# A change to a kernel

A Trainium2 kernel in raw Bass. Each change is traced through the code before it is run; then its result is given, and at the end why.

## The inputs

From the reference program:

~~~python
kernel_name = 'mk_gnn_resnorm_d4_gnn_r64_02f18a'
~~~

The reference program's inputs, by name, type and shape:

~~~text
x: float32 [100000, 64]
src: int32 [50000]
dst: int32 [50000]
edge_attr_32: float32 [50000, 32]
edge_attr_64: float32 [50000, 64]
edge_type_10: int32 [50000]
L0_gnn_W1: float32 [64, 128]
L0_gnn_b1: float32 [128]
L0_gnn_W2: float32 [128, 64]
L0_gnn_b2: float32 [64]
L1_gnn_W_out: float32 [64, 64]
L1_gnn_b_out: float32 [64]
L1_gnn_attn_w: float32 [128]
L1_gnn_res_W: float32 [64, 64]
L1_gnn_res_b: float32 [64]
L2_gnn_relation_weight: float32 [10, 64, 64]
L2_gnn_res_fc_w: float32 [64, 64]
L2_gnn_res_fc2_w: float32 [64, 64]
L3_gnn_mW1: float32 [160, 128]
L3_gnn_mb1: float32 [128]
L3_gnn_mW2: float32 [128, 64]
L3_gnn_mb2: float32 [64]
L3_gnn_uW1: float32 [128, 128]
L3_gnn_ub1: float32 [128]
L3_gnn_uW2: float32 [128, 64]
L3_gnn_ub2: float32 [64]
~~~

## The kernel

This version passes the check below. Parts that the changes do not touch are left out, as marked.

~~~python
from contextlib import ExitStack
import concourse.bass as bass
from concourse import mybir
F32 = mybir.dt.float32
BF16 = mybir.dt.bfloat16
I32 = mybir.dt.int32
F16 = mybir.dt.float16
ALU = mybir.AluOpType
ACT = mybir.ActivationFunctionType
AX_X = mybir.AxisListType.X
P = 128
NODES = 100000
EDGES = 50000
D = 64
# ... lines 15 to 19 left out
SLOPE = 0.01
BLOCKS = 98
# ... lines 22 to 26 left out
EDGE_BLOCK = TILES * P
# ... lines 28 to 49 left out
    def done(self, n):
        return self.part(n, self.step)
# ... lines 52 to 58 left out
    def done(self, n):
        return self.of.part(n, self.k)
# ... lines 61 to 66 left out
    def done(self, n):
        return self.base[n % self.depth] + self.step * (n // self.depth + 1)
    def end_phase(self):
        self.base = [b + self.step * len(range(k, self.turns, self.depth)) for k, b in enumerate(self.base)]
class Signals:
# ... lines 72 to 74 left out
    def get(self, name, step=1, turns=BLOCKS):
        if name not in self.made:
            self.made[name] = Signal(self.ctx, self.nc, name)
        signal = self.made[name]
        signal.step, signal.turns = step, turns
        self.used.append(signal)
        return signal
# ... lines 82 to 103 left out
def over_turns(*stages):
    for turn in range(max(lag + blocks for _, lag, blocks in stages)):
        for stage, lag, blocks in stages:
            if 0 <= turn - lag < blocks:
                stage(turn - lag)
# ... lines 109 to 111 left out
def build(nc, ctx, ins, out):
    sig = Signals(ctx, nc)
    def sem(name):
        return ctx.enter_context(nc.semaphore(name))
    def sb(c, name, shape, dt=F32):
        return c.enter_context(nc.sbuf_tensor(f"{name}_{sig.phase}", shape, dt))
# ... lines 118 to 193 left out
    with ExitStack() as c:
# ... lines 195 to 205 left out
        same = [sb(c, f"same{k}", [BLOCKS, EDGE_BLOCK]) for k in range(2)]
# ... lines 207 to 293 left out
        with nc.Block() as block:
# ... lines 295 to 314 left out
            def _(dve):
# ... lines 316 to 510 left out
                for half in range(2):
                    k = slice(half * D, half * D + D)
                    vec.scalar_tensor_tensor(out=slope[k, :], in0=made_t[1][k, 0:D], scalar=SLOPE, in1=ident[k, k],
                                             op0=ALU.mult, op1=ALU.add).then_inc(*v.one())
                vec.tensor_scalar(bent_pair[:, :, :], cen_pair[:, :, 0:D], 1.0 - SLOPE, None, ALU.mult).then_inc(*v.one())
# ... lines 516 to 717 left out
    class Nodes:
        def __init__(self, c, layer, fed_by=None):
# ... lines 720 to 731 left out
            self.scale = sb(c, f"{tag}_scale", [P, 2, ROWS])
# ... lines 733 to 741 left out
            if layer == "update":
                self.whole = sb(c, "n_whole", [P, 2, ROWS, D])
                self.joined = sig.get("n_joined")
            if gcn:
                self.conv = sb(c, "n_conv", [P, 4, ROWS, D])
                self.wide = sb(c, "n_wide", [P, AHEAD, ROWS, W0])
                self.convolved, self.conv_copied, self.numbered = sig.get("n_convolved"), sig.get("n_conv_copied"), sig.get("n_numbered")
                self.widened = sig.get("n_widened")
# ... lines 750 to 753 left out
            self.turned, self.copied = (sig.get("n_turned"), sig.get("n_copied")) if fed_by is None else (sig.get("turned"), sig.get("copied"))
            if layer != "attention":
                self.projected, self.bent = sig.get("n_projected"), sig.get("n_bent")
            self.summed, self.squared = sig.get(f"{tag}_summed"), sig.get(f"{tag}_squared")
            self.powered, self.rooted = sig.get(f"{tag}_powered"), sig.get(f"{tag}_rooted")
            self.inverted, self.ready = sig.get(f"{tag}_inverted"), sig.get(f"{tag}_ready")
# ... lines 760 to 795 left out
        def turn(self, pe, n):
            if self.fed_by is None:
                pe.wait_ge(self.loaded[n], self.loaded.done(n))
                if n >= 1:
                    pe.wait_ge(self.copied[n - 1], self.copied.done(n - 1))
            else:
                pe.wait_ge(self.fed_by.ready[n], self.fed_by.ready.done(n))
                if n >= 1:
                    pe.wait_ge(self.copied[n - 1], self.copied.done(n - 1))
# ... lines 805 to 811 left out
        def project(self, pe, n):
            pe.wait_ge(self.copied[n], self.copied.done(n))
# ... lines 814 to 833 left out
        def sum_up(self, pe, n):
            if self.gcn:
                pe.wait_ge(self.conv_copied[n], self.conv_copied.done(n))
            elif self.layer == "attention":
                pe.wait_ge(self.copied[n], self.copied.done(n))
# ... lines 839 to 875 left out
            last.then_inc(self.summed[n], 1)
        def copy(self, act, n):
            act.wait_ge(self.turned[n], self.turned.done(n))
            if n >= 4:
                act.wait_ge(self.summed[n - 4], self.summed.done(n - 4))
            nc.scalar.activation(self.turned_s[:, n % 4, :], self.turned_t[:, :], ACT.Copy).then_inc(self.copied[n], 1)
        def widen(self, act, n):
# ... lines 883 to 885 left out
            nc.scalar.activation(self.wide[:, n % AHEAD, :, 0:D], self.rows[:, n % AHEAD], ACT.Copy).then_inc(self.widened[n], 1)
        def bend(self, act, n):
# ... lines 888 to 891 left out
            else:
                if n >= 2:
                    act.wait_ge(self.summed[n - 2], self.summed.done(n - 2))
            if self.mlp:
                nc.scalar.activation(self.hidden[:, n % 2], self.hidden_t[:, :, :], ACT.Relu,
                                     bias=(b1_col if self.gcn else u_b1)[:, 0:1]).then_inc(self.bent[n], 1)
            else:
                nc.scalar.activation(self.hidden[:, n % 2, :], self.hidden_t[:, :], ACT.Relu).then_inc(self.bent[n], 1)
        def squares(self, act, n):
            act.wait_ge(self.summed[n], self.summed.done(n))
            if n >= 2:
                act.wait_ge(self.powered[n - 2], self.powered.done(n - 2))
            nc.scalar.activation(self.square[:, n % 2].rearrange("p (g j) d -> p g j d", g=2), self.sums(n)[:, :, :, 0:D], ACT.Square,
                                 scale=0.125).then_inc(self.squared[n], 1)
        def join_rows(self, dve, n):
            dve.wait_ge(self.summed[n], self.summed.done(n))
# ... lines 908 to 912 left out
        def squares_joined(self, act, n):
# ... lines 914 to 916 left out
            nc.scalar.activation(self.square[:, n % 2], self.whole[:, n % 2], ACT.Square, scale=0.125).then_inc(self.squared[n], 1)
        def scale_joined(self, dve, n):
# ... lines 919 to 922 left out
            nc.vector.tensor_tensor(self.res[:, n % 4], self.whole[:, n % 2], over_width(self.scale[:, n % 2], P, ROWS, D),
# ... lines 924 to 939 left out
        def powers(self, dve, n):
# ... lines 941 to 944 left out
        def invert(self, dve, n):
# ... lines 946 to 948 left out
            nc.vector.reciprocal(self.scale[:, n % 2], self.deviation[:, n % 2]).then_inc(self.inverted[n], 1)
        def scale_rows(self, dve, n):
# ... lines 951 to 955 left out
            nc.vector.tensor_tensor(self.res[:, n % 4].rearrange("p (g j) d -> p g j d", g=2), self.sums(n),
                                    self.scale[:, n % 2].rearrange("p (g j) -> p g j", g=2).unsqueeze(3).to_broadcast([P, 2, 4, D]),
                                    ALU.mult).then_inc(self.ready[n], 1)
    def own_phase():
        with ExitStack() as c:
# ... lines 961 to 966 left out
            scaled_made, rooted_made = sig.get("scaled_made"), sig.get("rooted_made")
            scaled_out, rooted_out = sig.landing("scaled_out"), sig.landing("rooted_out")
            slots_set = sem("slots_set")
            with nc.Block() as block:
                @block.gpsimd
                def _(pool):
                    def gather(n):
# ... lines 974 to 988 left out
                    over_turns((gather, 0, BLOCKS))
                @block.sync
                def _(sp):
# ... lines 992 to 1005 left out
                    over_turns((store_fed, AHEAD + FED_LAG + 2, BLOCKS), (store, AHEAD + 4, BLOCKS), (store_own, AHEAD + 1, BLOCKS), (load, 0, BLOCKS),
# ... lines 1007 to 1013 left out
                def _(pe):
# ... lines 1015 to 1020 left out
                    def sum_up(n):
                        nodes.sum_up(pe, n)
                    def turn_fed(n):
                        fed.turn(pe, n)
                    def sum_fed(n):
                        fed.sum_up(pe, n)
                    over_turns((sum_up, 3, BLOCKS), (convolve, 2, BLOCKS), (project, 1, BLOCKS), (turn, 0, BLOCKS),
                               (sum_fed, FED_LAG + 1, BLOCKS), (turn_fed, FED_LAG, BLOCKS))
                @block.scalar
                def _(act):
# ... lines 1031 to 1047 left out
                    over_turns((squares, 3, BLOCKS), (roots, 3, BLOCKS), (bend, 1, BLOCKS), (copy, 0, BLOCKS), (widen, 0, BLOCKS),
                               (squares_fed, FED_LAG + 1, BLOCKS), (copy_fed, FED_LAG, BLOCKS), (roots_fed, FED_LAG + 1, BLOCKS))
                @block.vector
                def _(dve):
# ... lines 1052 to 1068 left out
                    def powers(n):
                        nodes.powers(dve, n)
# ... lines 1071 to 1074 left out
                    def powers_fed(n):
                        fed.powers(dve, n)
# ... lines 1077 to 1080 left out
                    over_turns((powers, 3, BLOCKS), (invert, 3, BLOCKS), (scale_rows, 3, BLOCKS), (copy_conv, 2, BLOCKS),
# ... lines 1082 to 1084 left out
    class SlotNorm:
        def __init__(self, c, width=D, eased=False, masked=True, stored=True, sums=2):
# ... lines 1087 to 1092 left out
            self.scale = sb(c, "s_scale", [P, 2, TILES])
            self.masked = sb(c, "s_masked", [P, 2, TILES])
            self.res = sb(c, "s_res", [P, 4, TILES, width])
            self.summed, self.squared = sig.get("s_summed"), sig.get("s_squared")
            self.powered, self.rooted = sig.get("s_powered"), sig.get("s_rooted")
            self.inverted, self.ready = sig.get("s_inverted"), sig.get("s_ready")
            if eased:
                self.eased_made = sig.get("s_eased")
            if masked:
                self.masked_made = sig.get("s_masked")
            if stored:
                self.stored = sig.landing("s_stored")
        def squares(self, act, n):
            act.wait_ge(self.summed[n], self.summed.done(n))
            if n >= 2:
                act.wait_ge(self.powered[n - 2], self.powered.done(n - 2))
            nc.scalar.activation(self.square[:, n % 2], self.sum_t[n % self.sums][:, :, 0:D], ACT.Square, scale=0.125).then_inc(self.squared[n], 1)
        def powers(self, dve, n):
# ... lines 1111 to 1127 left out
        def invert(self, dve, n):
# ... lines 1129 to 1131 left out
            nc.vector.reciprocal(self.scale[:, n % 2], self.deviation[:, n % 2]).then_inc(self.inverted[n], 1)
        def mask(self, dve, n, by):
# ... lines 1134 to 1136 left out
            nc.vector.tensor_tensor(self.masked[:, n % 2], self.scale[:, n % 2], by, ALU.mult).then_inc(self.masked_made[n], 1)
        def scale_rows(self, dve, n, masked=True, stored=None):
# ... lines 1139 to 1141 left out
            by = self.masked if masked else self.scale
# ... lines 1143 to 1164 left out
    def first_conv_phase():
        with ExitStack() as c:
# ... lines 1167 to 1172 left out
            scan = sb(c, "a_scan", [P, 2, EDGE_BLOCK])
# ... lines 1174 to 1183 left out
            scaled, index_kept, turned, scanned = sig.get("scaled"), sig.get("index_kept"), sig.get("turned"), sig.get("scanned")
            projected, bent, convolved = sig.get("projected"), sig.get("bent"), sig.get("convolved")
            conv_made, terms_made = sig.get("conv_made"), sig.get("terms_made")
            zeros_set = sem("a_zeros_set")
            with nc.Block() as block:
                @block.gpsimd
                def _(pool):
                    def gather(n):
# ... lines 1192 to 1206 left out
                    over_turns((gather, 0, BLOCKS))
                @block.sync
                def _(sp):
# ... lines 1210 to 1234 left out
                    over_turns((store_nodes, 7, BLOCKS), (store, 7, BLOCKS), (load, 0, BLOCKS), (load_nodes, 0, BLOCKS), (load_rooted, 3, BLOCKS),
# ... lines 1236 to 1241 left out
                def _(pe):
# ... lines 1243 to 1250 left out
                    def project(n):
# ... lines 1252 to 1256 left out
                        nc.tensor.matmul(hidden_t[:, :], w1_2[:, :], scan[:, n % 2, :], start=False, stop=True).then_inc(projected[n], 1)
# ... lines 1258 to 1268 left out
                    def sum_nodes(n):
                        nodes.sum_up(pe, n)
                    over_turns((sum_nodes, 2, BLOCKS), (convolve, 3, BLOCKS), (project_nodes, 1, BLOCKS), (turn, 1, BLOCKS),
                               (turn_nodes, 0, BLOCKS), (project, 2, BLOCKS))
                @block.scalar
                def _(act):
                    def bend(n):
# ... lines 1276 to 1278 left out
                        nc.scalar.activation(hidden[:, n % 2, :], hidden_t[:, :], ACT.Relu).then_inc(bent[n], 1)
# ... lines 1280 to 1287 left out
                    over_turns((bend, 3, BLOCKS), (squares_nodes, 2, BLOCKS), (roots_nodes, 2, BLOCKS), (bend_nodes, 1, BLOCKS),
                               (copy_nodes, 0, BLOCKS))
                @block.vector
                def _(dve):
# ... lines 1292 to 1294 left out
                    def scale(n):
# ... lines 1296 to 1302 left out
                    def sum_up(n):
# ... lines 1304 to 1309 left out
                        carry = scan[:, (n - 1) % 2, EDGE_BLOCK - 1:EDGE_BLOCK] if n else 0.0
                        nc.vector.tensor_tensor_scan(scan[:, n % 2, :], same[:, (n // GROUP) % 2, place_of(n)], rows_t[n % 2][:, :], carry,
# ... lines 1312 to 1324 left out
                    def powers_nodes(n):
                        nodes.powers(dve, n)
# ... lines 1327 to 1330 left out
                    over_turns((powers_nodes, 2, BLOCKS), (scale_conv, 3, BLOCKS), (add_terms, 3, BLOCKS), (invert_nodes, 2, BLOCKS),
                               (scale_nodes, 2, BLOCKS), (sum_up, 1, BLOCKS), (scale, 0, BLOCKS))
            sig.end_phase()
    def second_conv_phase():
        with ExitStack() as c:
# ... lines 1336 to 1340 left out
            scan = sb(c, "b_scan", [P, 2, EDGE_BLOCK])
# ... lines 1342 to 1345 left out
            turned, scanned = sig.get("turned"), sig.get("scanned")
# ... lines 1347 to 1349 left out
            with nc.Block() as block:
                @block.gpsimd
                def _(pool):
                    def gather(n):
# ... lines 1354 to 1367 left out
                    over_turns((gather, 0, BLOCKS))
                @block.sync
                def _(sp):
# ... lines 1371 to 1375 left out
                    def load_flags(g):
# ... lines 1377 to 1381 left out
                        if g >= 2:
                            sp.wait_ge(norm.summed[0], norm.summed.done(g * GROUP - GROUP - 1))
# ... lines 1384 to 1390 left out
                    over_turns((store_nodes, 8, BLOCKS), (store, 7, BLOCKS), (load, 0, BLOCKS), (load_nodes, 0, BLOCKS),
# ... lines 1392 to 1395 left out
                def _(pe):
# ... lines 1397 to 1404 left out
                    def add_up(n):
# ... lines 1406 to 1410 left out
                        for t in range(TILES):
# ... lines 1412 to 1414 left out
                            last = nc.tensor.matmul(to[:, t, :], scan[:, n % 2, k], cen2[:, :], start=False, stop=True,
                                                    skip_group_check=True)
                        last.then_inc(norm.summed[n], 1)
# ... lines 1418 to 1421 left out
                    def sum_nodes(n):
                        nodes.sum_up(pe, n)
                    over_turns((sum_nodes, 2, BLOCKS), (add_up, 2, BLOCKS), (project_nodes, 1, BLOCKS), (turn, 1, BLOCKS),
                               (turn_nodes, 0, BLOCKS))
                @block.scalar
                def _(act):
# ... lines 1428 to 1439 left out
                    over_turns((squares_nodes, 3, BLOCKS), (squares, 2, BLOCKS), (roots_nodes, 3, BLOCKS), (roots, 2, BLOCKS),
                               (bend_nodes, 1, BLOCKS), (copy_nodes, 0, BLOCKS))
                @block.vector
                def _(dve):
                    nc.vector.memset(root[:, :, :], 0.0).then_inc(zeros_set, 1)
                    def sum_up(n):
                        dve.wait_ge(turned[n], turned.done(n))
                        dve.wait_ge(flags_in[n // GROUP], flags_in.done(n // GROUP))
                        if n >= 2:
                            dve.wait_ge(norm.summed[n - 2], norm.summed.done(n - 2))
                        if n >= 1:
                            dve.wait_ge(scanned[n - 1], scanned.done(n - 1))
                        carry = scan[:, (n - 1) % 2, 0:1] if n else 0.0
                        nc.vector.tensor_tensor_scan(scan[:, n % 2, ::-1], same[:, (n // GROUP) % 2, place_of(block_of(n))][:, ::-1], rows_t[:, ::-1], carry,
                                                     ALU.mult, ALU.add).then_inc(scanned[n], 1)
                    def powers(n):
                        norm.powers(dve, n)
# ... lines 1457 to 1462 left out
                    def scale(n):
# ... lines 1464 to 1466 left out
                    def powers_nodes(n):
                        nodes.powers(dve, n)
# ... lines 1469 to 1472 left out
                    over_turns((powers_nodes, 3, BLOCKS), (join_nodes, 2, BLOCKS), (powers, 2, BLOCKS), (ease, 2, BLOCKS),
                               (invert_nodes, 3, BLOCKS), (scale_nodes, 3, BLOCKS), (invert, 2, BLOCKS), (mask, 2, BLOCKS),
                               (scale, 2, BLOCKS), (sum_up, 1, BLOCKS))
            sig.end_phase()
    class Softmax:
        def __init__(self, c, chunk, back, many_shares):
# ... lines 1479 to 1501 left out
            self.first_in, self.low_in = sig.get("f_first_in", 16 * (1 + n), 1), sig.landing("f_low_in", 2, 2, n)
            self.beta_out = sig.landing("f_beta_out", 1, 2, n)
            self.scored = sig.get("f_scored", 1, n)
            vector, tensor, scalar = sig.get("f_vector", V_STEPS, n), sig.get("f_tensor", 5, n), sig.get("f_scalar", 4, n)
            self.raised, self.peaks_run, self.entered, self.peaked = (Step(vector, k) for k in (1, 3, 4, 5))
            self.belows, self.falls, self.spans, self.fell, self.gaps = (Step(vector, k) for k in (6, 7, 8, 9, 10))
            self.summed, self.fades_copied, self.totals_run, self.total_entered = (Step(vector, k) for k in (11, 12, 14, 15))
# ... lines 1509 to 1635 left out
        def sum_rows(self, dve, c):
# ... lines 1637 to 1640 left out
            nc.vector.tensor_tensor_scan(self.run(self.total[:, :]), self.run(self.decay[:, :]), self.run(self.weight[:, :]), 0.0,
                                         ALU.mult, ALU.add).then_inc(self.summed[c], 1)
        def turn_sums(self, pe, c):
            pe.wait_ge(self.summed[c], self.summed.done(c))
# ... lines 1645 to 1717 left out
    def attention_phase():
        X = CHUNK + 11
        RING, SCANS = X + 4, X + 4
        with ExitStack() as c:
# ... lines 1722 to 1728 left out
            scan = sb(c, "t_scan", [P, SCANS, EDGE_BLOCK])
# ... lines 1730 to 1732 left out
            score_kept, weighed, source_matched = sig.get("score_kept"), sig.get("weighed"), sig.get("source_matched")
            turned, scanned = sig.get("turned", 1, BLOCKS + X), sig.get("scanned", 1, BLOCKS + X)
            cleared = sem("t_cleared")
            with nc.Block() as block:
                @block.gpsimd
                def _(pool):
                    def gather(n):
# ... lines 1740 to 1758 left out
                    over_turns((gather, 0, BLOCKS))
                @block.sync
                def _(sp):
# ... lines 1762 to 1779 left out
                    over_turns((load, 0, BLOCKS), (load_soft, 0, BLOCKS), soft.after(11, soft.store_betas, sp), (load_betas, X, BLOCKS),
# ... lines 1781 to 1783 left out
                def _(pe):
# ... lines 1785 to 1795 left out
                    def match(n):
# ... lines 1797 to 1800 left out
                        nc.tensor.matmul(soft.score_t[:, :], soft.slide(score_cols, n), scan[:, n % SCANS, :],
# ... lines 1802 to 1809 left out
                    def add_up(b):
# ... lines 1811 to 1816 left out
                        for t in range(TILES):
                            k = slice(t * P, (t + 1) * P)
                            nc.tensor.matmul(to[:, t, :], scan[:, n % SCANS, k], w_out_cen[:, :], start=False, stop=False,
                                             skip_group_check=True)
                            last = nc.tensor.matmul(to[:, t, :], scan[:, b % SCANS, k], res_pair[:, 1, :], start=False, stop=True,
                                                    skip_group_check=True)
                        last.then_inc(norm.summed[b], 1)
                    def turn_shares(eng, k):
                        soft.turn_shares(eng, k, weighed, (k - 1) * CHUNK - 1)
                    over_turns((turn, 1, BLOCKS + X), (add_up, X + 2, BLOCKS), (match, 2, BLOCKS),
# ... lines 1827 to 1830 left out
                def _(act):
# ... lines 1832 to 1837 left out
                    over_turns((roots, X + 3, BLOCKS), (squares, X + 2, BLOCKS),
                               soft.after(3, keep_chunk, act), soft.after(7, soft.weigh, act))
                @block.vector
                def _(dve):
                    nc.vector.memset(rows[:, :, :, :], 0.0).then_inc(cleared, 1)
                    nc.vector.memset(scan[0:D, :, :], 0.0).then_inc(cleared, 1)
# ... lines 1844 to 1853 left out
                    def sum_up(n):
# ... lines 1855 to 1861 left out
                        if n >= SCANS:
                            dve.wait_ge(norm.summed[n - SCANS], norm.summed.done(n - SCANS))
# ... lines 1864 to 1866 left out
                        carry = scan[k, (n - 1) % SCANS, EDGE_BLOCK - 1:EDGE_BLOCK] if n else 0.0
                        nc.vector.tensor_tensor_scan(scan[k, n % SCANS, :], keep[k, n % 4, :], rows_t[n % 2][k, :], carry,
                                                     ALU.mult, ALU.add).then_inc(scanned[n], 1)
                    def powers(n):
                        norm.powers(dve, n)
# ... lines 1872 to 1878 left out
                        dve.wait_ge(source_matched[n], source_matched.done(n))
                        if n // CHUNK - 2 >= 0:
                            dve.wait_ge(soft.scored[n // CHUNK - 2], soft.scored.done(n // CHUNK - 2))
                        nc.vector.tensor_reduce(source_score[:, (n // CHUNK) % 2, :, n % CHUNK], matched[:, n % 2], AX_X,
                                                ALU.add).then_inc(score_kept[n], 1)
                    def invert(n):
                        norm.invert(dve, n)
                    def mask(n):
                        norm.mask(dve, n, is_last[:, cols_of(n)])
                    def scale(n):
                        norm.scale_rows(dve, n)
                    over_turns((invert, X + 3, BLOCKS), (weigh, X, BLOCKS), (sum_up, 1, BLOCKS + X), (match_source, 1, BLOCKS), (mask, X + 3, BLOCKS),
                               (scale, X + 3, BLOCKS), (powers, X + 2, BLOCKS), (keep_score, 1, BLOCKS),
                               soft.after(4, soft.raise_rows, dve), soft.after(5, soft.run_peaks, dve),
                               soft.after(6, soft.enter_peaks, dve), soft.after(6, soft.raise_all, dve), soft.after(6, soft.soften, dve),
                               soft.after(8, soft.sum_rows, dve), soft.after(9, soft.copy_fades, dve),
                               soft.after(9, soft.run_totals, dve), soft.after(10, soft.enter_totals, dve),
                               soft.after(10, soft.sum_all, dve), soft.after(10, soft.share_out, dve))
            sig.end_phase()
    def relation_phase():
        CH = 7
        X = CH + 8
        RING, SCANS = X + 4, X + 6
        with ExitStack() as c:
            soft = Softmax(c, CH, True, False)
            norm = SlotNorm(c, sums=1)
            got = sb(c, "r_got", [P, RING, TILES, D])
            rows = sb(c, "r_rows", [P, 3, TILES, P])
            keep = sb(c, "r_keep", [P, 3, EDGE_BLOCK])
            scan = sb(c, "r_scan", [P, SCANS, EDGE_BLOCK])
            masked = sb(c, "r_masked", [P, 2, PAIRS, EDGE_BLOCK])
            half = sb(c, "r_half", [P, 3, EDGE_BLOCK], BF16)
            pick = sb(c, "r_pick", [P, 4, EDGE_BLOCK], BF16)
            feats = sb(c, "r_feats", [P, 3, TILES, 2, D])
            picked = sb(c, "r_picked", [P, 2, EDGE_BLOCK])
            bent = sb(c, "r_bent", [P, 2, EDGE_BLOCK])
            pair = sb(c, "r_pair", [P, 2, EDGE_BLOCK])
            flipped = sb(c, "r_flipped", [P, 2, EDGE_BLOCK])
            mixed = sb(c, "r_mixed", [P, 2, EDGE_BLOCK])
            plain = sb(c, "r_plain", [P, EDGE_BLOCK])
            leaky = sb(c, "r_leaky", [P, 2, EDGE_BLOCK])
            rows_t = pb(c, "r_rows_t", [P, EDGE_BLOCK])
            both_t = pb(c, "r_both_t", [P, EDGE_BLOCK])
            source_t = pb(c, "r_source_t", [P, EDGE_BLOCK])
            own_t = pb(c, "r_own_t", [P, EDGE_BLOCK])
            out_t = pb(c, "r_out_t", [P, EDGE_BLOCK])
            gathered = sig.landing("gathered", TILES)
            own_in, same_in, beta_in = sig.landing("own_in"), sig.landing("same_in"), sig.landing("beta_in")
            feats_in, half_in, pick_in = sig.landing("feats_in", 4), sig.landing("half_in", 1), sig.landing("pick_in", 2)
            weighed = sig.get("weighed")
            turned, scanned, copied = sig.get("turned", 1, BLOCKS + X), sig.get("scanned", 1, BLOCKS + X), sig.get("copied", 1, BLOCKS + X)
            joined, masks_made, projected = sig.get("joined"), sig.get("masks_made", PAIRS), sig.get("projected")
            picked_made, bent_made, paired, scored = sig.get("picked"), sig.get("bent"), sig.get("paired"), sig.get("scored")
            own_moved, moved_made, mixed_made, written = sig.get("sum_kept"), sig.get("moved"), sig.get("mixed", 2), sig.get("written")
            plain_made, leaked = sig.get("rising"), sig.get("leaked")
            cleared, tops_cleared = sem("r_cleared"), sem("r_tops_cleared")
            def block_of(n):
                return BLOCKS - 1 - n
            with nc.Block() as block:
                @block.gpsimd
                def _(pool):
                    def gather(n):
                        if n >= RING:
                            pool.wait_ge(weighed[n - RING], weighed.done(n - RING))
                        if n >= 4:
                            pool.wait_ge(gathered[n - 4], gathered.done(n - 4))
                        if n >= 4:
                            pool.wait_ge(scanned[n - 4], scanned.done(n - 4))
                        for t in range(TILES):
                            if t == 1 and n >= 4:
                                pool.wait_ge(masks_made[n - 4], masks_made.part(n - 4, 1))
                            if t == 2 and n >= 4:
                                pool.wait_ge(masks_made[n - 4], masks_made.done(n - 4))
                            col = block_of(n) * TILES + t
                            nc.gpsimd.indirect_dma_start(
                                out=got[:, n % RING, t, :], out_offset=None, in_=x2_table,
                                in_offset=bass.IndirectOffsetOnAxis(ap=slot_idx[:, 0, col:col + 1], axis=0)
                            ).then_inc(gathered[n], 16)
                    def pair_up(n):
                        pool.wait_ge(bent_made[n], bent_made.done(n))
                        pool.wait_ge(picked_made[n], picked_made.done(n))
# ... lines 1960 to 1966 stand in the diff
                    sp.wait_ge(cleared, 2)
                    def load(n):
                        b = block_of(n)
                        if n >= 3:
                            sp.wait_ge(turned[n - 3], turned.done(n - 3))
                        sp.dma_start(rows[:, n % 3, :, D:P], of_slots(x2_table, b)).then_inc(own_in[n], 16)
                        if n >= 3:
                            sp.wait_ge(scanned[n - 3], scanned.done(n - 3))
                        sp.dma_start(keep[D:P, n % 3, :], flags_of(flags_f[1], b, D)).then_inc(same_in[n], 16)
                    def load_feats(n):
                        b = block_of(n)
                        attr, first = ins["edge_attr_64"], b * EDGE_BLOCK
                        if n >= 3:
                            sp.wait_ge(masks_made[n - 3], masks_made.done(n - 3))
                        sp.dma_start(half[:, n % 3, :], flags_of(half_b, b, P)).then_inc(half_in[n], 16)
                        if n >= 3:
                            sp.wait_ge(projected[n - 3], projected.done(n - 3))
                        for k in range(2):
                            if b == BLOCKS - 1:
                                whole = LEFT // P
                                sp.dma_start(feats[:, n % 3, 0:whole, k, :],
                                             attr[first:first + whole * P, :].rearrange("(t p) d -> p t d", p=P)).then_inc(feats_in[n], 16)
                                sp.dma_start(feats[0:LEFT - whole * P, n % 3, whole, k, :],
                                             attr[first + whole * P:EDGES, :]).then_inc(feats_in[n], 16)
                            else:
                                for h in range(2):
                                    sp.dma_start(feats[:, n % 3, 2 * h:2 * h + 2, k, :],
                                                 of_slots(attr, b)[:, 2 * h:2 * h + 2, :]).then_inc(feats_in[n], 16)
                        if n >= 4:
                            sp.wait_ge(picked_made[n - 4], picked_made.done(n - 4))
                        for k in range(2):
                            sp.dma_start(pick[k * D:k * D + D, n % 4, :], flags_of(pick_b[k], b, D)).then_inc(pick_in[n], 16)
                    def load_betas(m):
                        sp.wait_ge(soft.beta_out[m // CH], soft.beta_out.done(m // CH))
                        sp.wait_ge(scanned[m + X - 3], scanned.done(m + X - 3))
                        sp.dma_start(keep[0:D, (m + X) % 3, :], flags_of(betas[1], block_of(m), D)).then_inc(beta_in[m], 16)
# ... lines 2003 to 2007 left out
                    over_turns((load, 0, BLOCKS), (load_feats, 0, BLOCKS), (load_soft, 1, BLOCKS), soft.after(9, soft.store_betas, sp),
# ... lines 2009 to 2011 left out
                def _(pe):
# ... lines 2013 to 2023 left out
                    def join(n):
                        pe.wait_ge(gathered[n], gathered.done(n))
                        pe.wait_ge(copied[n], copied.done(n))
# ... lines 2027 to 2056 left out
                    def write(m):
                        pe.wait_ge(mixed_made[m], mixed_made.done(m))
                        if m >= 1:
                            pe.wait_ge(plain_made[m - 1], plain_made.done(m - 1))
                        nc.tensor.matmul(out_t[:, :], fc_both[:, :], mixed[:, m % 2, :], start=True, stop=True,
                                         skip_group_check=True).then_inc(written[m], 1)
                    def add_up(m):
                        if m == 0:
                            pe.wait_ge(tops_cleared, 1)
                        pe.wait_ge(leaked[m], leaked.done(m))
# ... lines 2067 to 2069 left out
                        for t in range(TILES):
                            k = slice(t * P, (t + 1) * P)
                            nc.tensor.matmul(to[:, t, :], leaky[:, m % 2, k], cen2[:, 0:D], start=(t == 0), stop=False, skip_group_check=True)
                            last = nc.tensor.matmul(to[:, t, :], scan[:, m % SCANS, k], cen_pair[:, 1, 0:D], start=False, stop=True,
                                                    skip_group_check=True)
                        last.then_inc(norm.summed[m], 1)
                    def turn_shares(eng, k):
                        soft.turn_shares(eng, k, soft.total_entered, k)
                    over_turns((turn, 1, BLOCKS + X), (write, X + 3, BLOCKS), (match, 4, BLOCKS), (join, 1, BLOCKS),
                               soft.after(6, soft.turn_ends, pe), soft.after(8, soft.turn_sums, pe), soft.after(9, turn_shares, pe),
                               (add_up, X + 4, BLOCKS), soft.after(6, soft.turn_peaks, pe), soft.after(8, soft.turn_totals, pe),
                               (project, 2, BLOCKS))
                @block.scalar
                def _(act):
                    def copy(n):
                        act.wait_ge(scanned[n], scanned.done(n))
                        if n >= SCANS:
                            act.wait_ge(norm.summed[n - SCANS], norm.summed.done(n - SCANS))
                        if n == X:
                            act.wait_ge(tops_cleared, 1)
                        k = slice(0 if n >= X else D, P if n < BLOCKS else D)
                        nc.scalar.activation(scan[k, n % SCANS, :], both_t[k, :], ACT.Copy).then_inc(copied[n], 1)
                    def bend(n):
                        act.wait_ge(projected[n], projected.done(n))
                        if n >= 2:
                            act.wait_ge(paired[n - 2], paired.done(n - 2))
                        nc.scalar.activation(bent[:, n % 2, :], own_t[:, :], ACT.Tanh).then_inc(bent_made[n], 1)
                    def move_own(m):
                        if m >= 2:
                            act.wait_ge(mixed_made[m - 2], mixed_made.part(m - 2, 1))
                        nc.scalar.activation(flipped[0:D, m % 2, :], scan[D:P, m % SCANS, :], ACT.Copy).then_inc(own_moved[m], 1)
                    def move(m):
                        if m + X >= 0:
                            act.wait_ge(copied[m + X], copied.done(m + X))
                        if m >= 2:
                            act.wait_ge(mixed_made[m - 2], mixed_made.done(m - 2))
                        nc.scalar.activation(flipped[D:P, m % 2, :], scan[0:D, (m + X) % SCANS, :], ACT.Copy).then_inc(moved_made[m], 1)
                    def take(m):
                        act.wait_ge(written[m], written.done(m))
                        if m >= 1:
                            act.wait_ge(leaked[m - 1], leaked.done(m - 1))
                        nc.scalar.activation(plain[:, :], out_t[:, :], ACT.Copy).then_inc(plain_made[m], 1)
                    def squares(m):
                        norm.squares(act, m)
                    def roots(m):
                        norm.roots(act, m)
                    def keep_chunk(eng, k):
                        soft.keep(eng, k, ACT.Copy, None)
                    over_turns(soft.after(5, keep_chunk, act), (copy, 1, BLOCKS + X), (bend, 3, BLOCKS), (move, X + 1, BLOCKS), (move_own, X + 1, BLOCKS),
                               (take, X + 3, BLOCKS), (squares, X + 4, BLOCKS), (roots, X + 4, BLOCKS), soft.after(7, soft.weigh, act))
                @block.vector
                def _(dve):
                    nc.vector.memset(rows[:, :, :, :], 0.0).then_inc(cleared, 1)
                    nc.vector.memset(feats[:, :, :, :, :], 0.0).then_inc(cleared, 1)
                    dve.wait_ge(cleared, 2)
                    nc.vector.memset(scan[0:D, :, :], 0.0).then_inc(tops_cleared, 1)
                    dve.wait_ge(tops_cleared, 1)
                    def weigh(m):
                        n = m + X
                        dve.wait_ge(soft.shares_kept[m // CH], soft.shares_kept.done(m // CH))
                        dve.wait_ge(gathered[m], gathered.done(m))
                        if n >= 3:
                            dve.wait_ge(turned[n - 3], turned.done(n - 3))
                        row = soft.row_of(m)
                        nc.vector.tensor_tensor(rows[:, n % 3, :, 0:D], got[:, m % RING, :, :],
                                                soft.own_share[:, (m // CH) % 2, :, row:row + 1].to_broadcast([P, TILES, D]),
                                                ALU.mult).then_inc(weighed[m], 1)
                    def sum_up(n):
                        dve.wait_ge(turned[n], turned.done(n))
                        lower, upper = n >= X, n < BLOCKS
                        if lower:
                            if n >= X:
                                dve.wait_ge(beta_in[n - X], beta_in.done(n - X))
                        if upper:
                            dve.wait_ge(same_in[n], same_in.done(n))
                        if min(n, BLOCKS) - 1 >= 0:
                            dve.wait_ge(masks_made[min(n, BLOCKS) - 1], masks_made.done(min(n, BLOCKS) - 1))
                        if n >= 1:
                            dve.wait_ge(copied[n - 1], copied.done(n - 1))
                        k = slice(0 if lower else D, P if upper else D)
                        carry = scan[k, (n - 1) % SCANS, 0:1] if n else 0.0
                        nc.vector.tensor_tensor_scan(both_t[k, ::-1], keep[k, n % 3, ::-1], rows_t[k, ::-1], carry,
                                                     ALU.mult, ALU.add).then_inc(scanned[n], 1)
                    def mask(n):
                        dve.wait_ge(joined[n], joined.done(n))
                        dve.wait_ge(half_in[n], half_in.done(n))
                        if n >= 2:
                            dve.wait_ge(projected[n - 2], projected.done(n - 2))
                        for k in range(PAIRS):
                            nc.vector.scalar_tensor_tensor(out=masked[:, n % 2, k, :], in0=half[:, n % 3, :], scalar=float(k),
                                                           in1=both_t[:, :], op0=ALU.is_equal, op1=ALU.mult).then_inc(masks_made[n], 1)
                    def pick_out(n):
                        dve.wait_ge(projected[n], projected.done(n))
                        dve.wait_ge(pick_in[n], pick_in.done(n))
# ... lines 2164 to 2178 stand in the diff
                            dve.wait_ge(norm.summed[m - 2], norm.summed.done(m - 2))
                        nc.vector.scalar_tensor_tensor(out=leaky[:, m % 2, :], in0=plain[:, :], scalar=SLOPE, in1=plain[:, :],
                                                       op0=ALU.mult, op1=ALU.max).then_inc(leaked[m], 1)
                    def powers(m):
                        norm.powers(dve, m)
                    def invert(m):
                        norm.invert(dve, m)
                    def select(m):
                        norm.mask(dve, m, is_first[:, cols_of(block_of(m))])
                    def scale(m):
# ... lines 2189 to 2195 stand in the diff
                               soft.after(5, soft.raise_rows, dve), soft.after(6, soft.enter_peaks, dve), soft.after(6, soft.raise_all, dve),
                               soft.after(6, soft.soften, dve), soft.after(7, soft.sum_rows, dve),
                               (invert, X + 4, BLOCKS), (select, X + 4, BLOCKS), (scale, X + 4, BLOCKS),
                               soft.after(8, soft.enter_totals, dve), soft.after(8, soft.sum_all, dve), soft.after(8, soft.share_out, dve))
            sig.end_phase()
    def message_phase():
        with ExitStack() as c:
            norm = SlotNorm(c, masked=False, stored=False)
            rows = sb(c, "m_rows", [P, 4, TILES, P])
            feats = sb(c, "m_feats", [P, 4, TILES, DE])
            feats_s = sb(c, "m_feats_s", [P, 2, EDGE_BLOCK])
            keep = sb(c, "m_keep", [P, 2, GROUP * EDGE_BLOCK], BF16)
            same = sb(c, "m_same", [P, 2, GROUP * EDGE_BLOCK], BF16)
            count = sb(c, "m_count", [P, 2, GROUP * EDGE_BLOCK], BF16)
            both = sb(c, "m_both", [P, 4, EDGE_BLOCK])
            total = sb(c, "m_total", [P, 2, EDGE_BLOCK])
            hidden = sb(c, "m_hidden", [P, 2, EDGE_BLOCK])
            rows_t = [pb(c, f"m_rows_t{h}", [P, EDGE_BLOCK]) for h in range(2)]
            feats_t = pb(c, "m_feats_t", [DE, EDGE_BLOCK])
            hidden_t = [pb(c, f"m_hidden_t{h}", [P, EDGE_BLOCK]) for h in range(2)]
            new_t = pb(c, "m_new_t", [P, EDGE_BLOCK])
            gathered, scattered = sig.landing("gathered", TILES), sig.landing("scattered", TILES)
            own_in, feats_in = sig.landing("own_in"), sig.landing("feats_in", 2)
            flags_in, count_in = sig.landing("flags_in", 2, 2, GROUPS), sig.landing("root_in", 1, 2, GROUPS)
            turned, feats_turned, scanned = sig.get("turned"), sig.get("feats_turned"), sig.get("scanned")
            feats_copied, projected, bent, summed = sig.get("feats_copied"), sig.get("projected"), sig.get("bent"), sig.get("added")
            renewed, curved = sig.get("renewed"), sig.get("curved")
            zeros_set = sem("m_zeros_set")
            with nc.Block() as block:
                @block.gpsimd
                def _(pool):
                    def gather(n):
                        if n >= 4:
                            pool.wait_ge(turned[n - 4], turned.done(n - 4))
                        for t in range(TILES):
                            nc.gpsimd.indirect_dma_start(
                                out=rows[:, n % 4, t, 0:D], out_offset=None, in_=x3_table,
                                in_offset=bass.IndirectOffsetOnAxis(ap=slot_idx[:, 1, n * TILES + t:n * TILES + t + 1], axis=0)
                            ).then_inc(gathered[n], 16)
                    def scatter(n):
# ... lines 2236 to 2241 left out
                    over_turns((gather, 0, BLOCKS), (scatter, 5, BLOCKS))
# ... lines 2243 to 2245 left out
                def _(sp):
# ... lines 2247 to 2262 left out
                    def load_flags(g):
                        if g >= 2:
                            sp.wait_ge(summed[0], summed.done(g * GROUP - GROUP - 1))
# ... lines 2266 to 2270 left out
                    over_turns((load, 0, BLOCKS), (by_groups(load_flags), 0, BLOCKS))
                @block.tensor
                def _(pe):
# ... lines 2274 to 2288 left out
                    def project(n):
                        pe.wait_ge(scanned[n], scanned.done(n))
                        pe.wait_ge(feats_copied[n], feats_copied.done(n))
                        if n >= 2:
                            pe.wait_ge(summed[n - 2], summed.done(n - 2))
# ... lines 2294 to 2296 left out
                    def renew(n):
# ... lines 2298 to 2302 left out
                        pe.wait_ge(summed[n], summed.done(n))
                        nc.tensor.matmul(new_t[:, :], m_w2u[:, :], total[:, n % 2, :], start=False, stop=True).then_inc(renewed[n], 1)
                    def add_up(n):
# ... lines 2306 to 2315 left out
                        last.then_inc(norm.summed[n], 1)
                    over_turns((add_up, 4, BLOCKS), (renew, 3, BLOCKS), (turn_feats, 1, BLOCKS), (turn, 1, BLOCKS), (project, 2, BLOCKS))
                @block.scalar
                def _(act):
                    def copy_feats(n):
# ... lines 2321 to 2325 left out
                        nc.scalar.activation(feats_s[0:DE, n % 2, :], feats_t[:, :], ACT.Copy).then_inc(feats_copied[n], 1)
                    def bend(n):
                        act.wait_ge(projected[n], projected.done(n))
                        nc.scalar.activation(hidden_t[n % 2][:, :], hidden_t[n % 2][:, :], ACT.Relu, bias=m_b1[:, 0:1]).then_inc(bent[n], 1)
                    def curve(n):
                        act.wait_ge(renewed[n], renewed.done(n))
                        if n >= 2:
                            act.wait_ge(norm.summed[n - 2], norm.summed.done(n - 2))
                        nc.scalar.activation(hidden[:, n % 2, :], new_t[:, :], ACT.Relu, bias=u_b1[:, 0:1]).then_inc(curved[n], 1)
# ... lines 2335 to 2338 left out
                    over_turns((roots, 5, BLOCKS), (squares, 4, BLOCKS), (curve, 3, BLOCKS), (copy_feats, 1, BLOCKS), (bend, 2, BLOCKS))
                @block.vector
                def _(dve):
# ... lines 2342 to 2345 left out
                    def spread_own(n):
                        dve.wait_ge(turned[n], turned.done(n))
                        dve.wait_ge(flags_in[n // GROUP], flags_in.done(n // GROUP))
                        if n >= 4:
                            dve.wait_ge(norm.summed[n - 4], norm.summed.done(n - 4))
# ... lines 2351 to 2355 left out
                    def sum_up(n):
# ... lines 2357 to 2359 left out
                        if n >= 1:
                            dve.wait_ge(summed[n - 1], summed.done(n - 1))
                        carry = total[:, (n - 1) % 2, EDGE_BLOCK - 1:EDGE_BLOCK] if n else 0.0
                        nc.vector.tensor_tensor_scan(total[:, n % 2, :], same[:, (n // GROUP) % 2, place_of(n)], hidden_t[n % 2][:, :], carry,
                                                     ALU.mult, ALU.add).then_inc(summed[n], 1)
                    def powers(n):
                        norm.powers(dve, n)
                    def invert(n):
                        norm.invert(dve, n)
                    def scale(n):
                        norm.scale_rows(dve, n, masked=False, stored=scattered)
                    over_turns((invert, 5, BLOCKS), (spread_own, 1, BLOCKS), (scale, 5, BLOCKS), (powers, 4, BLOCKS), (sum_up, 2, BLOCKS))
# ... lines 2372 to 2399 left out
~~~

## The check

Each version is built for the chip and then run in the instruction-level simulator with its race detector on. The run must end, and the outputs must be finite and agree with the reference within bounds. A version can fail by a data race, a semaphore race, a deadlock, NaN or inf, wrong values, a read of memory that it has not written, or a refusal by the build. The simulator fills memory that was never written with NaN and refuses most reads of bytes that still belong to an earlier tile.

## Change 1, to the kernel above

~~~diff
--- before.py
+++ after.py
@@ -1960,7 +1960,17 @@
                         if n >= 2:
                             pool.wait_ge(scored[n - 2], scored.done(n - 2))
                         nc.gpsimd.tensor_tensor(pair[:, n % 2, :], picked[:, n % 2, :], bent[:, n % 2, :], ALU.mult).then_inc(paired[n], 1)
-                    over_turns((gather, 0, BLOCKS), (pair_up, 6, BLOCKS))
+                    def mix(m):
+                        pool.wait_ge(own_moved[m], own_moved.done(m))
+                        pool.wait_ge(copied[m + X], copied.done(m + X))
+                        if m >= 2:
+                            pool.wait_ge(written[m - 2], written.done(m - 2))
+                        nc.gpsimd.tensor_tensor(mixed[0:D, m % 2, :], flipped[0:D, m % 2, :], scan[0:D, (m + X) % SCANS, :],
+                                                ALU.add).then_inc(mixed_made[m], 1)
+                        pool.wait_ge(moved_made[m], moved_made.done(m))
+                        nc.gpsimd.tensor_tensor(mixed[D:P, m % 2, :], flipped[D:P, m % 2, :], scan[D:P, m % SCANS, :],
+                                                ALU.mult).then_inc(mixed_made[m], 1)
+                    over_turns((gather, 0, BLOCKS), (mix, X + 5, BLOCKS), (pair_up, 6, BLOCKS))
                 @block.sync
                 def _(sp):
                     soft.load_first(sp)
@@ -2164,15 +2174,6 @@
                         if n >= 2:
                             dve.wait_ge(paired[n - 2], paired.done(n - 2))
                         nc.vector.tensor_tensor(picked[:, n % 2, :], source_t[:, :], pick[:, n % 4, :], ALU.mult).then_inc(picked_made[n], 1)
-                    def mix(m):
-                        dve.wait_ge(own_moved[m], own_moved.done(m))
-                        if m + X >= 0:
-                            dve.wait_ge(copied[m + X], copied.done(m + X))
-                        if m >= 2:
-                            dve.wait_ge(written[m - 2], written.done(m - 2))
-                        nc.vector.tensor_tensor(mixed[0:D, m % 2, :], flipped[0:D, m % 2, :], scan[0:D, (m + X) % SCANS, :], ALU.add).then_inc(mixed_made[m], 1)
-                        dve.wait_ge(moved_made[m], moved_made.done(m))
-                        nc.vector.tensor_tensor(mixed[D:P, m % 2, :], flipped[D:P, m % 2, :], scan[D:P, m % SCANS, :], ALU.mult).then_inc(mixed_made[m], 1)
                     def leak(m):
                         dve.wait_ge(plain_made[m], plain_made.done(m))
                         if m >= 2:
@@ -2189,7 +2190,7 @@
                         norm.scale_rows(dve, m)
                     def keep_shares(eng, k):
                         soft.keep_shares(eng, k, weighed, (k - 1) * CH - 1)
-                    over_turns((sum_up, 1, BLOCKS + X), (pick_out, 3, BLOCKS), (mix, X + 2, BLOCKS),
+                    over_turns((sum_up, 1, BLOCKS + X), (pick_out, 3, BLOCKS),
                                soft.after(6, soft.run_peaks, dve), soft.after(8, soft.copy_fades, dve),
                                soft.after(8, soft.run_totals, dve), soft.after(9, keep_shares, dve), (weigh, X, BLOCKS), (mask, 1, BLOCKS),
                                (powers, X + 4, BLOCKS), (leak, X + 3, BLOCKS),
~~~

### Trace

1. Hunks in order.
   - Hunk 1 (Pool): adds `mix(m)` as two `nc.gpsimd.tensor_tensor` instructions. They read `flipped`, `scan` and write `mixed`. They wait on `own_moved`, `copied`, `written`, `moved_made` and increment `mixed_made`. Pool order becomes `(gather, 0)`, `(mix, X + 5)`, `(pair_up, 6)`.
   - Hunk 2 (DVE): deletes `mix` with its four waits.
   - Hunk 3 (DVE): deletes `(mix, X + 2, BLOCKS)` from the stage list.
   - Constants: CH = 7, X = 15, RING = 19, SCANS = 21, so the new lag is 20.

2. Legality. Both instructions take SBUF tensors only: `flipped`, `scan` and `mixed` all come from `sb`. The Trainium skill's GPSIMD page bars PSUM operands, and none is present. In each instruction all operands start at one partition: 0 for the add, 64 for the multiply. fp32 add and mult are ordinary elementwise work, and `pair_up` already issues the same form. The names `own_moved`, `moved_made`, `mixed_made`, `written`, `copied` are bound before the Block. No buffer grows.

3. Is `scan[0:D, (m + X) % SCANS, :]` written before Pool reads it? For m = 0 it is slot 15, written by `copy(15)` with `k = slice(0 if n >= X else D, ...)`, which covers the lower half. For m = 97 it is n = 112, slot 7, written by `copy(112)` on rows 0:64. `pool.wait_ge(copied[m + X], copied.done(m + X))` names exactly that increment. The dropped `if m + X >= 0` was always true.

4. Is `scan[D:P, m % SCANS, :]` ordered after `copy(m)` on Pool, where `mix(m)` does not itself wait `copied[m]`? Pool waits `copied[m + 15]`. `copy(m + 15)` waits `scanned[m + 15]`, and DVE issues that scan after `dve.wait_ge(copied[n - 1], ...)` for every earlier n, `copied[m]` among them. The chain is made of completion waits, and holds for m = 0 and for m = 97 alike.

5. Can a later `copy` overwrite a slot while Pool still reads it? The upper half of slot m % 21 is next written by `copy(m + 21)`, which waits `norm.summed[m]`. `add_up(m)` waits `leaked[m]`, which follows `plain_made[m]`, then `written[m]`, then `mixed_made.done(m)`, so both Pool reads have ended. The lower half of slot (m + 15) % 21 is next written by `copy(m + 36)`, gated by `summed[m + 15]`, which lies after `mixed_made` for m + 15 and hence after m on Pool. No overlap remains there.

6. `flipped` has two slots. RAW: `own_moved[m]` precedes the add, and `moved_made[m]` precedes the multiply. WAR: `move_own(m)` waits `mixed_made.part(m - 2, 1)` and `move(m)` waits `mixed_made.done(m - 2)`.
   Could count 1 be reached by the multiply instead of the add? Both go to one queue; the skill's PSUM page gives GpSimdE strict FIFO, and its GPSIMD page says a core starts N+1 only after its share of N, completion needing all eight. The multiply therefore cannot complete before the add.

7. The same page warns that consecutive Pool instructions are no barrier between cores. That matters only when Pool reads partitions Pool wrote. `mix` reads `flipped` and `scan` (ACT writes), and `pair_up` reads `picked` and `bent` (DVE, ACT). The add and multiply write disjoint halves of `mixed`. Reuse of `mixed[m % 2]` is closed by `pool.wait_ge(written[m - 2], written.done(m - 2))`, and `write(m)` waits the full count of 2.

8. Removed DVE waits: did another DVE access lean on them?
   - `copied[m + X]`: `sum_up(n)` waits `copied[n - 1]` itself before overwriting `both_t`.
   - `own_moved`, `moved_made`: only `mix` touched `flipped` on DVE.
   - `written[m - 2]`: only protected `mixed`; `leak(m)` has its own `plain_made[m]`, and its `norm.summed[m - 2]` protects `leaky`.
   Nothing is left uncovered in the printed stages.

9. Does the later lag deadlock? Let T be a turn of PE, ACT or DVE, and U a Pool turn. Needs on Pool at turn T:
   - PE `write(T - 18)` needs `mix(T - 18)`, which is Pool turn T + 2.
   - ACT `move(T - 16)` and `move_own(T - 16)` need `mix(T - 18)`, also T + 2.
   - ACT `take(T - 18)` and DVE `leak(T - 18)` follow that write.
   - PE `match(T - 4)` presumably needs `paired[T - 4]`, its wait being left out; that would be T + 2 again, through `pair_up`'s unchanged lag.
   - DVE `pick_out(T - 3)` needs `paired[T - 5]`, Pool T + 1.

10. Needs of Pool at turn U:
   - `gather(U)`: `weighed[U - 19]` is DVE turn U - 4; `scanned[U - 4]` and `masks_made[U - 4]` are DVE turn U - 3.
   - `mix(U - 20)`: `own_moved`, `moved_made` and `copied[U - 5]` are ACT turn U - 4; `written[U - 22]` is PE turn U - 4.
   - `pair_up(U - 6)`: `bent_made` and `picked_made` are turn U - 3; `scored[U - 8]` would be PE turn U - 4.
   With U = T + 2 the deepest need is turn T - 1. A trip round from turn T through Pool returns to a strictly earlier turn.

11. Real numbers. First: PE turn 18 holds `write(0)`, which needs `mix(0)` at Pool turn 20. `gather(20)` there needs `weighed[1]` (DVE turn 16), `scanned[16]` (DVE 17), `masks_made[16]` (DVE 17). In DVE turn 17 `mask` stands before `leak`, and `leak(0)` belongs to turn 18, so DVE gets there. `mix(0)` needs ACT turn 16. It closes.
   Middle: PE turn 68 needs `mix(50)` at Pool 70; `gather(70)` needs `masks_made[66]`, DVE 67, whose `joined[66]` is PE 67. That precedes turn 68.
   Last: `mix(97)` is Pool turn 117, with no gathers after turn 97; it needs `copied[112]`, ACT turn 113, and `written[95]`, PE turn 113.

12. Could delayed gathers starve a consumer? `join(n)` is PE turn n + 1 and needs `gather(n)` at Pool turn n, which stands behind `mix(n - 21)` in turn n - 1 and its ACT turn n - 5. `weigh(m)` comes 15 turns after its gather. The Softmax stages and part of the SP stage lags are left out, but the printed Softmax calls gain no Pool dependence.

13. Semaphores. `mixed_made` keeps two increments per m, now all on Pool, none left on DVE, so one ordered producer remains. `mixed_made` for m and m + 2 is separated by `written[m]`. Waiting on an older `copied` value while ACT has moved on is harmless, since every `copied` increment comes from ACT in order. Most of `Signal` is left out.

14. Weighing. The riskiest new access is Pool's read of `scan[D:P, m % SCANS, :]`, closed before by the chain behind `copied[m + X]` and after by `norm.summed[n - SCANS]` in `copy`. The next risk, a cycle from lag X + 5, closes because Pool turn T + 2 needs only turn T - 1. The arithmetic and operands are unchanged. The version is expected to pass.

Verdict before the run: it passes the check (chance of passing: 88 in 100).

### Result

The version failed with a data race.

~~~text
RaceCondition: Serialization hazard (Pool instruction with Q7 core 4 reading SBUF partitions 64-79 then Pool instruction with Q7 core 0 reading SBUF partitions 64-79): the earlier instruction completes at semaphore $159 >= 6784 and engine Pool has only waited for $159 >= 6720 when the current instruction issues; two Q7 cores both reading, or both writing, the same 16 SBUF partitions at the same time can corrupt data and hang the Pool engine (seen on trn2 hardware). Make the Pool engine wait for the earlier instruction's completion before it issues the current one.
Earlier instruction:
I-45937 :  PL DMACopy out=[dt.float32@r_got_5_set+448:[[4864, 128], [1, 64]]] in=[dt.float32@x2_table_set:[[64, 150528], [1, 64]], dt.int32@slot_idx_0_set+311:[[784, 128], [1, 1]], R[Pool_last_index_45935]] queue=qPoolDynamic mode=Copy oob_is_err=True cce_op=AluOpType.bypass single_packet=False ant_dge_precooked=False  update:S[gathered_0]+=16
Current instruction:
I-45942 :  PL TensorTensor wait:S[moved]>=1 out=[dt.float32@r_mixed_5_set+65536:[[1024, 64], [1, 512]]] in=[dt.float32@r_flipped_5_set+65536:[[1024, 64], [1, 512]], dt.float32@r_scan_5_set+688128:[[10752, 64], [1, 512]]] op=AluOpType.mult  update:S[mixed]++1
~~~

## Trying a fix

Cores are counted from an operand's start partition. The multiply on `D:P` therefore gives partitions 64-79 to core 0, whereas the earlier gather's 128-row `slot_idx` read uses core 4. Column 311 is `block_of(20) * TILES + 3`: `gather(20)` awaited `gathered[16]` (6720), and `mix(0)` follows without awaiting 6784. The change's `mixed[D:P, ...]` instruction on Pool sets this off. Gathers 17 to 19 are equally open before it, and none of Pool's own printed waits names the full-width `pair_up(m + 13)`; `pair_up(m + 14)` and the next gather are open behind it. The repair needs completion waits on both sides: the latest gather on each of four semaphores and the latest pairing before the multiply, and its own full count after. Placing them in `mix` covers every neighbour and keeps both instructions on Pool.

~~~diff
--- before.py
+++ after.py
@@ -1968,7 +1968,13 @@
                         nc.gpsimd.tensor_tensor(mixed[0:D, m % 2, :], flipped[0:D, m % 2, :], scan[0:D, (m + X) % SCANS, :],
                                                 ALU.add).then_inc(mixed_made[m], 1)
+                        newest = min(m + X + 5, BLOCKS - 1)
+                        for n in range(newest - 3, newest + 1):
+                            pool.wait_ge(gathered[n], gathered.done(n))
+                        before = min(m + X - 2, BLOCKS - 1)
+                        pool.wait_ge(paired[before], paired.done(before))
                         pool.wait_ge(moved_made[m], moved_made.done(m))
                         nc.gpsimd.tensor_tensor(mixed[D:P, m % 2, :], flipped[D:P, m % 2, :], scan[D:P, m % SCANS, :],
                                                 ALU.mult).then_inc(mixed_made[m], 1)
+                        pool.wait_ge(mixed_made[m], mixed_made.done(m))
                     over_turns((gather, 0, BLOCKS), (mix, X + 5, BLOCKS), (pair_up, 6, BLOCKS))
                 @block.sync
~~~

Before each multiply, gathers through `m + 20` and pairings through `m + 13`, capped at 97, have completed. Its own completion then precedes the next pairing or gather. Every added wait names work already issued on Pool, so no forward dependence or cycle arises, and no semaphore count or buffer changes. The add starts at partition 0, so its core mapping agrees with full-width work. The remaining risk is a dependency in the left-out PE or Softmax lines that the serialization fault hid. Chance of passing: 88 in 100.

The patched version passed the check.

The run confirms that the waits in `mix` clear the reported hazard and build no deadlock; the patched version was not run on a chip. The patch cures the fault with both instructions still on Pool. It gives up the overlap of each multiply with pending gathers and pairings, and with the Pool work behind it. From m = 1 the three older `gathered` waits repeat the previous turn's. No run tested the `paired` and trailing `mixed_made` waits alone. Whether `pair_up(m + 13)` is open before the multiply was judged from Pool's own printed waits; the left-out PE lines could hold a chain that already orders it. The four `gathered` semaphores are inferred from the waits on `n - 4` and the counts in the message, since the lines that set their number are left out.

## Why change 1 failed

The message decides it, with this rule: a Pool compute instruction's Q7 cores are counted from its operand's start partition, and two cores must not both read, or both write, the same 16 partitions at once. Before the change `mix` ran on DVE, and the printed Pool operands, those of `gather` and `pair_up`, all started at partition 0. The hazard is real on trn2: by the message it can corrupt data and hang the Pool engine.

The trace in hindsight. Step 7 went wrong: "That matters only when Pool reads partitions Pool wrote." It treated a write followed by a read as the only hazard between Q7 cores and never set `mix` beside the `gather` and `pair_up` around it. Step 2 noted that the multiply starts at partition 64 but drew nothing from it about which core reads which partitions. Step 14 then named the `scan[D:P, ...]` read as the riskiest access, yet weighed only its ordering against ACT.

The printed code showed the neighbours: the new stage list puts `mix(m)` between `gather(m + 20)` and `pair_up(m + 14)`, and `pool.wait_ge(gathered[n - 4], ...)` was Pool's only wait on gathers. The patched version adds the completions that were missing. The turn arithmetic of steps 9 to 11 holds.

To carry over. When compute on a partition slice moves to Pool, find every Pool instruction before and behind it that can be in flight with it, indirect gathers included, and that gives the same 16 partitions to another Q7 core because its operands start elsewhere. Where both read or both write those partitions, check that Pool waits for the earlier one's completion before it issues the later one.
